# Query-feature and attention-output transposes moved from TensorE to VectorE block transposes with a DRAM round trip

A Trainium2 kernel in Tile, reviewed for correctness before it was run.

## The reference

~~~python
import numpy as np
import jax
import jax.numpy as jnp
def _softmax(x, axis=-1):
    return jax.nn.softmax(x, axis=axis)
def _gelu(x):
    return jax.nn.gelu(x, approximate=True)
def _silu(x):
    return jax.nn.silu(x)
def _sigmoid(x):
    return jax.nn.sigmoid(x)
def _layernorm(x, axis=-1, eps=1e-05):
    m = jnp.mean(x, axis=axis, keepdims=True)
    v = jnp.var(x, axis=axis, keepdims=True)
    return (x - m) / jnp.sqrt(v + eps)
def _scatter_add(tgt, idx, src, axis=0):
    return tgt.at[idx].add(src)
def _segment_sum(src, seg, n):
    return jax.ops.segment_sum(src, seg, n)
kernel_name = 'mk_sandwich_d1_jaxref_r4_263028'
def setup_inputs(seed: int=0):
    np.random.seed(seed)
    _w = jnp.asarray
    def _L0_attn_setup():
        import jax, jax.numpy as jnp
        import numpy as np
        B, S, DM = (2, 512, 512)
        H, KVH, HD = (16, 4, 128)
        REP = H // KVH
        ROPE_BASE = 10000.0
        EPS = 1e-06
        def _rope_tables(seq_len, dim):
            inv_freq = 1.0 / ROPE_BASE ** (jnp.arange(0, dim, 2, dtype=jnp.float32) / dim)
            t = jnp.arange(seq_len, dtype=jnp.float32)
            freqs = jnp.outer(t, inv_freq)
            emb = jnp.concatenate([freqs, freqs], -1)
            return (jnp.cos(emb), jnp.sin(emb))
        def _rotate_half(x):
            d = x.shape[-1] // 2
            return jnp.concatenate([-x[..., d:], x[..., :d]], axis=-1)
        key = jax.random.key(seed)
        k0, k1, k2, k3, k4 = jax.random.split(key, 5)
        w = lambda k, o, i: jax.random.normal(k, (o, i), jnp.float32) * (1.0 / np.sqrt(i))
        return {'x': jax.random.normal(k0, (B, S, DM), jnp.float32), 'Wq': w(k1, H * HD, DM), 'Wk': w(k2, KVH * HD, DM), 'Wv': w(k3, KVH * HD, DM), 'Wo': w(k4, DM, H * HD)}
    _L0_attn_in = _L0_attn_setup()
    def _L0_ffn_setup():
        import jax, jax.numpy as jnp
        import numpy as np
        def _sparsify_2to4(h):
            B, S, I = h.shape
            g = h.reshape(B, S, I // 4, 4)
            a = jnp.abs(g)
            _, idx = jax.lax.top_k(a, 2)
            pos = jnp.arange(4)
            mask = (pos == idx[..., 0:1]) | (pos == idx[..., 1:2])
            return (g * mask.astype(g.dtype)).reshape(B, S, I)
        key = jax.random.key(seed)
        k1, k2, k3, k4 = jax.random.split(key, 4)
        B, S, H, I = (4, 512, 512, 2048)
        x = jax.random.normal(k1, (B, S, H), dtype=jnp.float32)
        w_gate = jax.random.normal(k2, (H, I), dtype=jnp.float32) / np.sqrt(H)
        w_up = jax.random.normal(k3, (H, I), dtype=jnp.float32) / np.sqrt(H)
        w_down = jax.random.normal(k4, (I, H), dtype=jnp.float32) / np.sqrt(I)
        return {'x': x, 'w_gate': w_gate, 'w_up': w_up, 'w_down': w_down}
    _L0_ffn_in = _L0_ffn_setup()
    _d = {'L0_attn_x': _L0_attn_in['x'], 'L0_attn_Wq': _L0_attn_in['Wq'], 'L0_attn_Wk': _L0_attn_in['Wk'], 'L0_attn_Wv': _L0_attn_in['Wv'], 'L0_attn_Wo': _L0_attn_in['Wo'], 'L0_ffn_w_gate': _L0_ffn_in['w_gate'], 'L0_ffn_w_up': _L0_ffn_in['w_up'], 'L0_ffn_w_down': _L0_ffn_in['w_down']}
    _x0 = _d['L0_attn_x']
    _d['L0_attn_x'] = jax.random.normal(jax.random.fold_in(jax.random.key(seed), 1), (2, 1024, 512), dtype=_x0.dtype)
    del _x0
    return _d
def reference(L0_attn_x, L0_attn_Wq, L0_attn_Wk, L0_attn_Wv, L0_attn_Wo, L0_ffn_w_gate, L0_ffn_w_up, L0_ffn_w_down):
    def _L0_attn_ref(x, Wq, Wk, Wv, Wo):
        import jax, jax.numpy as jnp
        import numpy as np
        B, S, DM = (2, 512, 512)
        H, KVH, HD = (16, 4, 128)
        REP = H // KVH
        ROPE_BASE = 10000.0
        EPS = 1e-06
        def _rope_tables(seq_len, dim):
            inv_freq = 1.0 / ROPE_BASE ** (jnp.arange(0, dim, 2, dtype=jnp.float32) / dim)
            t = jnp.arange(seq_len, dtype=jnp.float32)
            freqs = jnp.outer(t, inv_freq)
            emb = jnp.concatenate([freqs, freqs], -1)
            return (jnp.cos(emb), jnp.sin(emb))
        def _rotate_half(x):
            d = x.shape[-1] // 2
            return jnp.concatenate([-x[..., d:], x[..., :d]], axis=-1)
        bsz, seq_len, _ = x.shape
        q = (x @ Wq.T).reshape(bsz, seq_len, H, HD).transpose(0, 2, 1, 3)
        k = (x @ Wk.T).reshape(bsz, seq_len, KVH, HD).transpose(0, 2, 1, 3)
        v = (x @ Wv.T).reshape(bsz, seq_len, KVH, HD).transpose(0, 2, 1, 3)
        cos, sin = _rope_tables(seq_len, HD)
        cos, sin = (cos[None, None], sin[None, None])
        q = q * cos + _rotate_half(q) * sin
        k = k * cos + _rotate_half(k) * sin
        k = jnp.repeat(k, REP, axis=1)
        v = jnp.repeat(v, REP, axis=1)
        qf = jax.nn.elu(q) + 1.0
        kf = jax.nn.elu(k) + 1.0
        qf_t = qf.transpose(2, 0, 1, 3)
        kf_t = kf.transpose(2, 0, 1, 3)
        v_t = v.transpose(2, 0, 1, 3)
        def step(carry, inp):
            state, z = carry
            q_s, k_s, v_s = inp
            state = state + k_s[..., :, None] * v_s[..., None, :]
            z = z + k_s
            num = jnp.einsum('bhe,bhed->bhd', q_s, state)
            den = jnp.einsum('bhe,bhe->bh', q_s, z)[..., None] + EPS
            return ((state, z), num / den)
        init = (jnp.zeros((bsz, H, HD, HD), x.dtype), jnp.zeros((bsz, H, HD), x.dtype))
        _, out = jax.lax.scan(step, init, (qf_t, kf_t, v_t))
        out = out.transpose(1, 0, 2, 3).reshape(bsz, seq_len, H * HD)
        return out @ Wo.T
    def _L0_ffn_ref(x, w_gate, w_up, w_down):
        import jax, jax.numpy as jnp
        import numpy as np
        def _sparsify_2to4(h):
            B, S, I = h.shape
            g = h.reshape(B, S, I // 4, 4)
            a = jnp.abs(g)
            _, idx = jax.lax.top_k(a, 2)
            pos = jnp.arange(4)
            mask = (pos == idx[..., 0:1]) | (pos == idx[..., 1:2])
            return (g * mask.astype(g.dtype)).reshape(B, S, I)
        h = jax.nn.silu(jnp.einsum('bsh,hi->bsi', x, w_gate)) * jnp.einsum('bsh,hi->bsi', x, w_up)
        h_sparse = _sparsify_2to4(h)
        return jnp.einsum('bsi,ih->bsh', h_sparse, w_down)
    x = L0_attn_x
    x = x + _layernorm(_L0_attn_ref(_layernorm(x, axis=-1), L0_attn_Wq, L0_attn_Wk, L0_attn_Wv, L0_attn_Wo), axis=-1)
    x = x + _layernorm(_L0_ffn_ref(_layernorm(x, axis=-1), L0_ffn_w_gate, L0_ffn_w_up, L0_ffn_w_down), axis=-1)
    return x
_drawn_inputs = setup_inputs
def setup_inputs(seed=0):
    import zlib
    import numpy as np
    out = dict(_drawn_inputs(seed))
    spreads = {}
    factors = {}
    for name, (base, spread) in spreads.items():
        noise = np.random.default_rng([zlib.crc32(name.encode()), seed]).standard_normal(out[name].shape)
        drawn = base * np.exp(spread * noise) if base else spread * noise
        out[name] = jnp.asarray(drawn.astype(out[name].dtype))
    for name, factor in factors.items():
        out[name] = (out[name] * factor).astype(out[name].dtype)
    return out
~~~

## The kernel before

This version passed the check below.

~~~python
from contextlib import ExitStack
from functools import partial
import concourse.bass as bass
import concourse.tile as tile
from concourse import mybir
from concourse._compat import with_exitstack
from concourse.masks import make_identity
F32 = mybir.dt.float32
BF16 = mybir.dt.bfloat16
AF = mybir.ActivationFunctionType
ALU = mybir.AluOpType
PSUM = bass.MemoryType.PSUM
P = 128
B, S, DM = 2, 1024, 512
H, KVH, HD = 16, 4, 128
REP = H // KVH
DFF = 2048
NIC = DM // P
NC = S // P
NT = B * NC
NJB = DFF // 512
NM = NT // 4
LN_EPS = 1e-5
DEN_EPS = 1e-6
FACTORS = {1: (0, 0), 2: (1, 1), 3: (4, 2), 4: (2, 6), 5: (6, 3), 6: (3, 4), 7: (5, 5)}
@with_exitstack
def kernel_body(
    ctx: ExitStack,
    tc: tile.TileContext,
    x: bass.AP,
    wq: bass.AP,
    wk: bass.AP,
    wv: bass.AP,
    wo: bass.AP,
    w_gate: bass.AP,
    w_up: bass.AP,
    w_down: bass.AP,
    rope: bass.AP,
    out: bass.AP,
):
    nc = tc.nc
    const = ctx.enter_context(tc.tile_pool(name="const", bufs=1))
    small = ctx.enter_context(tc.tile_pool(name="small", bufs=3))
    dram = ctx.enter_context(tc.tile_pool(name="dram", bufs=1, space=bass.MemoryType.DRAM))
    ident = const.tile([P, P], F32, name="ident")
    make_identity(nc, ident)
    causal = const.tile([P, P], F32, name="causal")
    nc.gpsimd.memset(causal, 1.0)
    nc.gpsimd.affine_select(
        out=causal,
        in_=causal,
        compare_op=ALU.is_ge,
        fill=0.0,
        base=0,
        pattern=[[1, P]],
        channel_multiplier=-1,
    )
    eps = const.tile([P, 1], F32, name="eps")
    nc.gpsimd.memset(eps, LN_EPS)
    gu_dram = [
        [dram.tile([P, 7, 512], F32, name=f"gs{jb}"), dram.tile([P, 7, 512], F32, name=f"us{jb}")]
        for jb in range(NJB)
    ]
    d_dram = dram.tile([P, 7, NJB, 512], F32, name="d_dram")
    wkv_dram = dram.tile([P, 7, 2, 256], F32, name="wkv_dram")
    wq_dram = dram.tile([P, 7, 2, 512], F32, name="wq_dram")
    wo_dram = dram.tile([P, 7, 4, 256], F32, name="wo_dram")
    xf_dram = [dram.tile([P, 7, 2, P], F32, name=f"xf{c}") for c in range(NC)]
    y_dram = [dram.tile([P, B, DM], F32, name=f"y{c}") for c in range(NC)]
    x2_dram = [dram.tile([P, B, DM], F32, name=f"x2_{c}") for c in range(NC)]
    def columns(w, j):
        return w[:, j * 512 : (j + 1) * 512].rearrange("(c p) o -> p c o", p=P)
    def layernorm_scale(src, tag):
        st = small.tile([P, nc.vector.BN_STATS_DIM], F32, tag=f"st{tag}", name="st")
        nc.vector.bn_stats(st, src)
        mv = small.tile([P, nc.vector.BN_AGGR_DIM], F32, tag=f"mv{tag}", name="mv")
        nc.vector.bn_aggr(mv, st)
        sd = small.tile([P, 1], F32, tag=f"sd{tag}", name="sd")
        nc.scalar.activation(sd, mv[:, 1:2], AF.Sqrt, bias=eps)
        rs = small.tile([P, 1], F32, tag=f"rs{tag}", name="rs")
        nc.vector.reciprocal(rs, sd)
        return mv[:, 0:1], rs
    def normalize(dst, src, mean, rs):
        nc.vector.tensor_scalar(dst, src, mean, rs, ALU.subtract, ALU.mult)
    def strassen(pools, shape, product, c11, c12, c22, done):
        psum, keeps = pools
        def bank(name):
            t = psum.tile([P, 512], F32, tag="mm", name=name)
            return t[:, 0 : shape[1] * shape[2]].rearrange("p (h d) -> p h d", d=shape[2])
        def keep(b, name):
            t = keeps.tile(shape, F32, tag="keep", name=name)
            nc.scalar.copy(t, b)
            return t
        b = bank("cb")
        product(b, 1, True)
        s1 = keep(b, "u1")
        yield
        a = bank("ca")
        product(a, 2, True)
        nc.vector.tensor_tensor(c11, s1, a, ALU.add)
        yield
        product(b, 6, False)
        s2 = keep(b, "u2")
        yield
        e = bank("ce")
        product(e, 5, True)
        yield
        product(b, 7, False)
        s3 = keep(b, "u3")
        nc.vector.tensor_tensor(c22, s3, e, ALU.add)
        yield
        product(b, 4, False)
        done(b)
        yield
        product(e, 3, False)
        nc.vector.tensor_tensor(c12, s2, e, ALU.add)
        yield
    def together(*runs):
        live = list(runs)
        while live:
            live = [r for r in live if next(r, live) is not live]
    pool = {}
    half = [P, 2, 256]
    def place(m, tt):
        return tt // 2, 2 * m + tt % 2
    def combinations(t, b11, b12, b21, b22, engine=None):
        nc.vector.tensor_tensor(t[:, 0], b12, b11, ALU.subtract)
        nc.vector.tensor_tensor(t[:, 1], b22, t[:, 0], ALU.subtract)
        nc.vector.tensor_tensor(t[:, 2], b21, t[:, 1], ALU.subtract)
        (engine or nc.gpsimd).tensor_tensor(b12, b22, b12, ALU.subtract)
        return [b11, b21, b22, t[:, 0], t[:, 1], b12, t[:, 2]]
    def load_x2(m):
        xts = []
        for c in range(2 * m, 2 * m + 2):
            t = pool["fx"].tile([P, B, DM], F32, tag="fx", name="fx")
            nc.sync.dma_start(out=t, in_=x2_dram[c])
            xts.append(t)
        return [xts[tt % 2][:, tt // 2, :] for tt in range(4)]
    def ffn_normalize(xts):
        xns = []
        for tt in range(4):
            mean, rs = layernorm_scale(xts[tt], "f")
            xn = pool["ln"].tile([P, NIC, P], F32, tag="ln", name="fxn")
            normalize(xn.rearrange("p c d -> p (c d)"), xts[tt], mean, rs)
            xns.append(xn)
        return xns
    def ffn_input(xns, psum, tag, engine=None):
        xnT = pool["xs"].tile([P, NIC, 4 * P], F32, tag="fxnT", name="fxnT")
        for tt in range(4):
            pt = psum.tile([P, NIC, P], F32, tag=tag, name="psx")
            for j in range(NIC):
                nc.tensor.transpose(pt[:, j, :], xns[tt][:, j, :], ident)
            nc.scalar.copy(xnT[:, :, tt * P : (tt + 1) * P], pt)
        t = pool["xs"].tile([P, 3, 2, 256], F32, tag="fxt", name="fxt")
        return combinations(
            t,
            xnT[:, 0:2, 0:256],
            xnT[:, 0:2, 256:512],
            xnT[:, 2:4, 0:256],
            xnT[:, 2:4, 256:512],
            engine,
        )
    def load_gu(weights, i):
        w = pool["ring"].tile([P, 2, 2, P], F32, tag="gu", name="wgu")
        of = weights[:, FACTORS[i][0], :]
        nc.sync.dma_start(out=w.rearrange("p k j c -> p (k j c)"), in_=of)
        return w
    def project_ffn(load, xf):
        def product(bank, i, start):
            xi = FACTORS[i][1]
            w = load(i)
            for j in range(2):
                for k in range(2):
                    nc.tensor.matmul(
                        bank[:, j, :],
                        w[:, k, j, :],
                        xf[xi][:, k, :],
                        start=(start and j == 0 and k == 0),
                        stop=(j == 1 and k == 1),
                        skip_group_check=True,
                    )
        return product
    def gate(xf, jb, s, psum, load=None):
        def done(g21):
            nc.scalar.activation(s[:, 1::2, 0:256], g21, AF.Silu)
        yield from strassen(
            (psum, pool["keeps"]),
            half,
            project_ffn(load or partial(load_gu, gu_dram[jb][0]), xf),
            s[:, 0::2, 0:256],
            s[:, 0::2, 256:512],
            s[:, 1::2, 256:512],
            done,
        )
        nc.scalar.activation(s[:, 1::2, 256:512], s[:, 1::2, 256:512], AF.Silu)
        nc.scalar.activation(s[:, 0::2, :], s[:, 0::2, :], AF.Silu)
    def up(xf, jb, s, h, psum):
        def done(u21):
            nc.vector.tensor_tensor(h[:, 1::2, 0:256], s[:, 1::2, 0:256], u21, ALU.mult)
        yield from strassen(
            (psum, pool["keeps"]),
            half,
            project_ffn(partial(load_gu, gu_dram[jb][1]), xf),
            h[:, 0::2, 0:256],
            h[:, 0::2, 256:512],
            h[:, 1::2, 256:512],
            done,
        )
    def new_s(name):
        return pool["s"].tile([P, 4, 512], F32, tag="s", name=name)
    def hidden(xf, jb, s=None):
        h = pool["h"].tile([P, 4, 512], F32, tag="h", name="h")
        if s is None:
            s = new_s("s")
            together(gate(xf, jb, s, pool["ps"]), up(xf, jb, s, h, pool["ps"]))
        else:
            together(up(xf, jb, s, h, pool["ps"]))
        nc.vector.tensor_tensor(
            h[:, 1::2, 256:512], s[:, 1::2, 256:512], h[:, 1::2, 256:512], ALU.mult
        )
        nc.vector.tensor_tensor(h[:, 0::2, :], s[:, 0::2, :], h[:, 0::2, :], ALU.mult)
        a = new_s("a")
        for r in range(2):
            nc.scalar.activation(a[:, r::2, :], h[:, r::2, :], AF.Abs)
        g0 = pool["m"].tile([P, 3, 512], BF16, tag="g0", name="g0")
        nc.vector.tensor_tensor(
            g0, a[:, 0:1, :].broadcast_to([P, 3, 512]), a[:, 1:4, :], ALU.is_ge
        )
        g1 = pool["m"].tile([P, 2, 512], BF16, tag="g1", name="g1")
        nc.vector.tensor_tensor(
            g1, a[:, 1:2, :].broadcast_to([P, 2, 512]), a[:, 2:4, :], ALU.is_ge
        )
        g2 = pool["m"].tile([P, 512], BF16, tag="g2", name="g2")
        nc.vector.tensor_tensor(g2, a[:, 2, :], a[:, 3, :], ALU.is_ge)
        n = pool["m"].tile([P, 4, 512], BF16, tag="n", name="n")
        nc.vector.tensor_tensor(n[:, 0, :], g0[:, 0, :], g0[:, 1, :], ALU.add)
        nc.vector.tensor_tensor(n[:, 0, :], n[:, 0, :], g0[:, 2, :], ALU.add)
        nc.vector.tensor_tensor(n[:, 1, :], g1[:, 0, :], g0[:, 0, :], ALU.subtract)
        nc.vector.tensor_tensor(n[:, 1, :], n[:, 1, :], g1[:, 1, :], ALU.add)
        nc.vector.tensor_tensor(n[:, 2, :], g2, g0[:, 1, :], ALU.subtract)
        nc.vector.tensor_tensor(n[:, 2, :], n[:, 2, :], g1[:, 0, :], ALU.subtract)
        nc.vector.tensor_tensor(n[:, 3, :], g2, g1[:, 1, :], ALU.add)
        nc.vector.tensor_tensor(n[:, 3, :], n[:, 3, :], g0[:, 2, :], ALU.add)
        kept = ((2.0, ALU.is_ge), (1.0, ALU.is_ge), (0.0, ALU.is_ge), (1.0, ALU.is_le))
        for r, (count, op) in enumerate(kept):
            nc.vector.scalar_tensor_tensor(
                h[:, r, :], n[:, r, :], count, h[:, r, :], op, ALU.mult
            )
        t = pool["h"].tile([P, 3, 2, 256], F32, tag="ht", name="ht")
        return combinations(
            t, h[:, 0:2, 0:256], h[:, 0:2, 256:512], h[:, 2:4, 0:256], h[:, 2:4, 256:512]
        )
    def down(hf):
        def product(bank, i, start):
            wi, hi = FACTORS[i]
            w = pool["wd"].tile([P, NJB, 2, 256], F32, tag="wd", name="wd")
            nc.sync.dma_start(out=w.rearrange("p b k c -> p b (k c)"), in_=d_dram[:, wi])
            for jb in range(NJB):
                for j in range(2):
                    for k in range(2):
                        nc.tensor.matmul(
                            bank[:, j, :],
                            hf[jb][hi][:, k, j * P : (j + 1) * P],
                            w[:, jb, k, :],
                            start=(start and jb == 0 and j == 0 and k == 0),
                            stop=(jb == NJB - 1 and j == 1 and k == 1),
                            skip_group_check=True,
                        )
        y = pool["y"].tile([P, 4, DM], F32, tag="y", name="y")
        together(
            strassen(
                (pool["ps"], pool["keeps"]),
                half,
                product,
                y[:, 0:2, 0:256],
                y[:, 2:4, 0:256],
                y[:, 2:4, 256:512],
                lambda t: nc.scalar.copy(y[:, 0:2, 256:512], t),
            )
        )
        return y
    def ffn_output(m, tt, xt_, y):
        b, c = place(m, tt)
        mean, rs = layernorm_scale(y, "y")
        yn = pool["ln"].tile([P, DM], F32, tag="ln", name="fyn")
        normalize(yn, y, mean, rs)
        nc.gpsimd.tensor_tensor(yn, xt_, yn, ALU.add)
        nc.sync.dma_start(out=out[b, c * P : (c + 1) * P, :], in_=yn)
    STEPS = 2 * NC
    actx = ctx.enter_context(ExitStack())
    rctx = ctx.enter_context(ExitStack())
    def left(name, bufs, **more):
        return actx.enter_context(
            tc.tile_pool(name=name, bufs=bufs, reuse_waits="tile", **more)
        )
    def right(name, bufs):
        return rctx.enter_context(
            tc.tile_pool(name=name, bufs=bufs, side="right", reuse_waits="tile")
        )
    wo_pool = left("a_wo", 1)
    xp = left("a_x", 3)
    kv = left("a_kv", 2)
    qp = left("a_q", 2)
    ap_ = left("a_o", 1)
    stp = left("a_state", 2)
    ps_mm = left("ps_mm", 3, space=PSUM)
    ps_tr = left("ps_tr", 2, space=PSUM)
    ps_sc = left("ps_sc", 1, space=PSUM)
    ps_nm = left("ps_nm", 1, space=PSUM)
    wp = right("a_w", 1)
    prep = right("prep", 2)
    ln = right("a_ln", 2)
    rawp = right("a_raw", 2)
    def load_x(c):
        t = xp.tile([P, B, DM], F32, tag="x", name="x")
        nc.sync.dma_start(out=t, in_=x[:, c * P : (c + 1) * P, :].rearrange("b p d -> p b d"))
        return t
    def rows(w, first, blocks, col, width):
        return w[first * P : (first + blocks) * P, col : col + width].rearrange(
            "(k p) o -> p k o", p=P
        )
    def kv_quarter(gp, i, k):
        return rows((wk, wv)[i], 2 * k, 2, gp * 256, 256)
    def q_quarter(gp, i, k):
        return rows(wq, 2 * k, 2, (2 * gp + i) * 512, 512)
    def o_quarter(gp, i, k):
        return rows(wo, (2 * gp + k) * 4, 4, i * 256, 256)
    def new_factors(name, blocks, width):
        return (wo_pool if name == "wo" else wp).tile([P, 7, blocks, width], F32, tag=name, name=name)
    def sums(t, engine):
        a11, a12, a22, s2, s4, s3, s1 = (t[:, i] for i in range(7))
        for o, i0, i1, op in (
            (s1, s3, a22, ALU.add),
            (s3, a11, s3, ALU.subtract),
            (s2, s1, a11, ALU.subtract),
            (s4, a12, s2, ALU.subtract),
        ):
            engine.tensor_tensor(o, i0, i1, op)
            yield
    def load_quarters(t, quarter, engines):
        for n, (place, i, k) in enumerate(((0, 0, 0), (1, 0, 1), (5, 1, 0), (2, 1, 1))):
            engines[n % len(engines)].dma_start(out=t[:, place], in_=quarter(0, i, k))
    xt = {0: load_x(0)}
    wkv_sb = new_factors("wkv", 2, 256)
    load_quarters(wkv_sb, kv_quarter, (nc.scalar, nc.sync))
    wq_sb = new_factors("wq", 2, 512)
    load_quarters(wq_sb, q_quarter, (nc.scalar, nc.sync))
    rope_sb = rawp.tile([P, NC, 3, HD // 2], F32, name="rope_sb", bufs=1)
    nc.scalar.dma_start(out=rope_sb, in_=rope.rearrange("(c p) t d -> p c t d", p=P))
    xt[1] = load_x(1)
    wo_sb = new_factors("wo", 4, 256)
    load_quarters(wo_sb, o_quarter, (nc.sync,))
    xt[2] = load_x(2)
    weights = {0: (wkv_sb, wq_sb, wo_sb)}
    def prepare_load(src, view, dst):
        q = prep.tile([P, 4, 512], F32, tag="q", name="wraw")
        for to, of in src(q):
            nc.sync.dma_start(out=to, in_=of)
        return view(q), dst
    def prepare(units):
        loaded = prepare_load(*units[0])
        written = None
        yield
        for n in range(len(units)):
            (a11, a12, a21, a22), dst = loaded
            if written:
                written()
            for k, a in enumerate((a11, a12, a22)):
                nc.sync.dma_start(out=dst(k), in_=a)
            yield
            if n + 1 < len(units):
                loaded = prepare_load(*units[n + 1])
            nc.gpsimd.tensor_tensor(a22, a21, a22, ALU.add)
            nc.gpsimd.tensor_tensor(a21, a11, a21, ALU.subtract)
            yield
            nc.gpsimd.tensor_tensor(a11, a22, a11, ALU.subtract)
            nc.gpsimd.tensor_tensor(a12, a12, a11, ALU.subtract)
            def written(dst=dst, sums=(a11, a12, a21, a22)):
                for k, a in enumerate(sums):
                    nc.sync.dma_start(out=dst(3 + k), in_=a)
            yield
        written()
    def whole(of):
        return lambda q: [(q, of)]
    def quarters(quarter, part):
        def src(q):
            for n, (i, k) in enumerate(((0, 0), (0, 1), (1, 0), (1, 1))):
                of = quarter(1, i, k)[:, part]
                yield q[:, n, :].rearrange("p (k c) -> p k c", c=of.shape[2]), of
        return src
    def view_quarters(q):
        return [q[:, n, :] for n in range(4)]
    def view_gu(q):
        v = q.rearrange("p (h k) (j m c) -> p h k j m c", h=2, j=2, m=2)
        return [v[:, h, :, :, m, :] for m, h in ((0, 0), (0, 1), (1, 0), (1, 1))]
    def view_d(q):
        v = q.rearrange("p (h k) (m c) -> p h k m c", h=2, m=2)
        return [v[:, h, :, m, :] for m, h in ((0, 0), (0, 1), (1, 0), (1, 1))]
    def into_gu(t):
        return lambda n: t[:, n, :].rearrange("p (k j c) -> p k j c", k=2, j=2)
    def into_d(jb):
        return lambda n: d_dram[:, n, jb, :].rearrange("p (k c) -> p k c", k=2)
    def into_part(t, part):
        return lambda n: t[:, n, part]
    def part_of(t, part):
        return lambda n: t[:, n, part].rearrange("p k c -> p (k c)")
    def prepare_all():
        yield from sums(wo_sb, nc.gpsimd)
        units = []
        for quarter, t, parts in (
            (kv_quarter, wkv_dram, (slice(0, 2),)),
            (q_quarter, wq_dram, (slice(0, 1), slice(1, 2))),
            (o_quarter, wo_dram, (slice(0, 2), slice(2, 4))),
        ):
            for part in parts:
                units.append((quarters(quarter, part), view_quarters, part_of(t, part)))
        for jb in range(NJB):
            for i, w in enumerate((w_gate, w_up)):
                units.append((whole(columns(w, jb)), view_gu, into_gu(gu_dram[jb][i])))
        for jb in range(NJB):
            of = w_down[jb * 512 : (jb + 1) * 512, :].rearrange("(p r) o -> p r o", r=4)
            units.append((whole(of), view_d, into_d(jb)))
        yield from prepare(units)
    preparing = prepare_all()
    def transposed(src):
        t = ps_tr.tile([P, 4, P], F32, tag="tr", name="pst")
        for j in range(4):
            nc.tensor.transpose(t[:, j, :], src[:, j, :], ident)
        return t
    xf = {}
    def step_normalize(n):
        xns = []
        for b in range(B):
            mean, rs = layernorm_scale(xt[n][:, b, :], "a")
            normalize(xt[n][:, b, :], xt[n][:, b, :], mean, rs)
            xns.append(xt[n][:, b, :].rearrange("p (c d) -> p c d", c=NIC))
        return xns
    def step_input(n, xns):
        t = ln.tile([P, 7, 2, P], F32, tag="xf", name="xf")
        xf[n] = t
        for b in range(B):
            pt = transposed(xns[b])
            if b == 0:
                nc.scalar.copy(t[:, 0:2].rearrange("p q k d -> p (q k) d"), pt)
            else:
                nc.vector.tensor_tensor(t[:, 3], pt[:, 0:2, :], t[:, 0], ALU.subtract)
                nc.scalar.copy(t[:, 2], pt[:, 2:4, :])
        nc.vector.tensor_tensor(t[:, 4], t[:, 2], t[:, 3], ALU.subtract)
        nc.vector.tensor_tensor(t[:, 5], t[:, 4], t[:, 0], ALU.subtract)
        nc.vector.tensor_tensor(t[:, 6], t[:, 1], t[:, 4], ALU.subtract)
        nc.sync.dma_start(out=xf_dram[n], in_=t)
    def step_input_again(n):
        t = ln.tile([P, 7, 2, P], F32, tag="xf", name="xf")
        nc.sync.dma_start(out=t, in_=xf_dram[n - NC])
        xf[n] = t
    def project(w, x_):
        def product(bank, i, start):
            wi, xi = FACTORS[i]
            for k in range(2):
                nc.tensor.matmul(
                    bank.rearrange("p h d -> p (h d)"),
                    x_[:, xi, k, :],
                    w[:, wi, k, :],
                    start=(start and k == 0),
                    stop=(k == 1),
                    skip_group_check=True,
                )
        return product
    def strassen_a(width, product, c11, c12, c22, done):
        return strassen((ps_mm, qp), [P, width // HD, HD], product, c11, c12, c22, done)
    def features(src, c, dst):
        half = HD // 2
        cos = rope_sb[:, c, 0, :].unsqueeze(1).broadcast_to([P, 8, half])
        nsin = rope_sb[:, c, 1, :].unsqueeze(1).broadcast_to([P, 4, half])
        psin = rope_sb[:, c, 2, :].unsqueeze(1).broadcast_to([P, 4, half])
        u = rawp.tile([P, 4, HD], F32, tag="u", name="u")
        r = rawp.tile([P, 4, HD], F32, tag="r", name="r")
        nc.vector.tensor_tensor(
            u.rearrange("p h (t d) -> p (h t) d", t=2),
            src.rearrange("p h (t d) -> p (h t) d", t=2),
            cos,
            ALU.mult,
        )
        nc.vector.tensor_tensor(r[:, :, 0:half], src[:, :, half:HD], nsin, ALU.mult)
        nc.vector.tensor_tensor(r[:, :, half:HD], src[:, :, 0:half], psin, ALU.mult)
        nc.gpsimd.tensor_tensor(u, u, r, ALU.add)
        nc.scalar.activation(r, u, AF.Relu, scale=-1.0)
        nc.scalar.activation(r, r, AF.Exp, scale=-1.0)
        nc.vector.scalar_tensor_tensor(dst, u, 0.0, r, ALU.max, ALU.add)
    kf, kT, v1, qf = {}, {}, {}, {}
    GROUPS = ((0, 0), (1, 1), (0, 1), (1, 0))
    def kv_products(n):
        c = n % NC
        raw = rawp.tile([P, 4, HD], F32, tag="raw", name="kraw", bufs=4)
        v = kv.tile([P, 4, HD + 1], F32, tag="v1", name="v1")
        nc.gpsimd.memset(v[:, :, HD : HD + 1], 1.0)
        v1[n] = v
        yield from strassen_a(
            256,
            project(weights[n // NC][0], xf[n]),
            raw[:, 0:2, :],
            raw[:, 2:4, :],
            v[:, 2:4, 0:HD],
            lambda t: nc.scalar.copy(v[:, 0:2, 0:HD], t),
        )
        f = kv.tile([P, 4, HD], F32, tag="kf", name="kf")
        features(raw, c, f)
        kf[n] = f
    def k_transposed(n):
        t = kv.tile([P, 4, P], F32, tag="kT", name="kT")
        nc.scalar.copy(t, transposed(kf[n]))
        kT[n] = t
    def q_products(n):
        c = n % NC
        raw = [rawp.tile([P, REP, HD], F32, tag="raw", name="qraw", bufs=4) for _ in range(3)]
        def feature(i, src):
            f = qp.tile([P, REP, HD], F32, tag="qf", name="qf", bufs=3)
            features(src, c, f)
            qf[n, i] = f
        run = strassen_a(
            512,
            project(weights[n // NC][1], xf[n]),
            raw[0],
            raw[2],
            raw[1],
            lambda t: feature(2, t),
        )
        for i, _ in enumerate(run):
            if i == 1:
                feature(0, raw[0])
            elif i == 4:
                feature(1, raw[1])
            elif i == 6:
                feature(3, raw[2])
            yield
    state = {}
    qT, am, o = {}, {}, {}
    def q_transposed(n, i):
        t = qp.tile([P, REP, P], F32, tag="qT", name="qT")
        nc.scalar.copy(t, transposed(qf.pop((n, i))))
        qT[n, i] = t
    def scores(n, i):
        b, j = GROUPS[i]
        sc = ps_sc.tile([P, REP, P], F32, tag="sc", name="sc")
        nc.tensor.matmul(
            sc.rearrange("p h t -> p (h t)"),
            kT[n][:, 2 * b + j, :],
            qT[n, i].rearrange("p h t -> p (h t)"),
            start=True,
            stop=True,
        )
        t = qp.tile([P, REP, P], F32, tag="am", name="am")
        nc.vector.tensor_tensor(
            t, sc, causal.unsqueeze(1).broadcast_to([P, REP, P]), ALU.mult
        )
        am[n, i] = t
    def attend(n, i):
        b, j = GROUPS[i]
        c = n % NC
        v = v1[n][:, 2 * b + j, :]
        nm = ps_nm.tile([P, 2, 512], F32, tag="nm", name="nm")
        nmv = nm[:, :, 0 : 2 * (HD + 1)].rearrange("p i (j d) -> p i j d", j=2)
        q, a = qT.pop((n, i)), am.pop((n, i))
        for h in range(REP):
            dst = nmv[:, h // 2, h % 2, :]
            if c > 0:
                nc.tensor.matmul(dst, q[:, h, :], state[b, j], start=True, stop=False)
            nc.tensor.matmul(dst, a[:, h, :], v, start=(c == 0), stop=True)
        if c < NC - 1:
            ds = nm[:, 0, 2 * (HD + 1) : 3 * (HD + 1)]
            nc.tensor.matmul(ds, kf[n][:, 2 * b + j, :], v, start=True, stop=True)
        den = small.tile([P, 2, 2], F32, tag="den", name="den")
        nc.vector.tensor_scalar_add(den, nmv[:, :, :, HD], DEN_EPS)
        nc.vector.reciprocal(den, den)
        t = qp.tile([P, REP, HD], F32, tag="o", name="o")
        nc.vector.tensor_tensor(
            t.rearrange("p (i j) d -> p i j d", i=2),
            nmv[:, :, :, 0:HD],
            den.unsqueeze(3).broadcast_to([P, 2, 2, HD]),
            ALU.mult,
        )
        o[n, i] = t
        if c < NC - 1:
            new = stp.tile([P, HD + 1], F32, tag=f"s{b}{j}", name="state")
            if c == 0:
                nc.scalar.copy(new, ds)
            else:
                nc.vector.tensor_tensor(new, ds, state[b, j], ALU.add)
            state[b, j] = new
    def heads(t):
        return t.rearrange("p (h d) -> p h d", d=HD)
    later = []
    of = {}
    def factor(n, place, bufs):
        t = ap_.tile([P, REP, P], F32, tag=f"of{place}", name="of", bufs=bufs)
        of[n, place] = t
        return t
    def o_transposed(n, i):
        t = transposed(o.pop((n, i)))
        if i < 3:
            place = (0, 2, 1)[i]
            nc.scalar.copy(factor(n, place, 1 if place == 1 else 2), t)
        else:
            t1, t2, t3, t4 = (factor(n, 3 + k, 1) for k in range(4))
            nc.vector.tensor_tensor(t1, t, of[n, 0], ALU.subtract)
            nc.vector.tensor_tensor(t2, of[n, 2], t1, ALU.subtract)
            t3_engine = nc.gpsimd if n + 1 < STEPS else nc.vector
            t3_engine.tensor_tensor(t3, t2, of[n, 0], ALU.subtract)
            nc.vector.tensor_tensor(t4, of[n, 1], t2, ALU.subtract)
    def o_products(n):
        gp, c = n // NC, n % NC
        w = weights[gp][2]
        def product(bank, i, start):
            wi, xi = FACTORS[i]
            for k in range(4):
                nc.tensor.matmul(
                    bank.rearrange("p h d -> p (h d)"),
                    of[n, xi][:, k, :],
                    w[:, wi, k, :],
                    start=(start and k == 0),
                    stop=(k == 3),
                    skip_group_check=True,
                )
        y = ap_.tile([P, B, DM], F32, tag="y", name="y", bufs=2)
        if gp == 1:
            part = ap_.tile([P, B, DM], F32, tag="part", name="ypart")
            nc.sync.dma_start(out=part, in_=y_dram[c])
            xr = load_x(c)
        yield from strassen_a(
            256,
            product,
            heads(y[:, 0, 0:256]),
            heads(y[:, 1, 0:256]),
            heads(y[:, 1, 256:512]),
            lambda t: nc.scalar.copy(heads(y[:, 0, 256:512]), t),
        )
        if gp == 0:
            later.append(lambda: nc.sync.dma_start(out=y_dram[c], in_=y))
            return
        for b in range(B):
            nc.gpsimd.tensor_tensor(y[:, b, :], y[:, b, :], part[:, b, :], ALU.add)
            mean, rs = layernorm_scale(y[:, b, :], "o")
            normalize(y[:, b, :], y[:, b, :], mean, rs)
            nc.gpsimd.tensor_tensor(xr[:, b, :], xr[:, b, :], y[:, b, :], ALU.add)
        later.append(lambda: nc.sync.dma_start(out=x2_dram[c], in_=xr))
    def load_pass(place, name, blocks, width, of_):
        t = new_factors(name, blocks, width)
        for f in range(7):
            nc.sync.dma_start(out=t[:, f], in_=of_[:, f])
        w = list(weights.get(1, (None,) * 3))
        w[place] = t
        weights[1] = tuple(w)
    def run(g, times):
        for _ in range(times):
            next(g, None)
    def finish(g):
        for _ in g:
            pass
    with tc.manual_schedule(
        engines={mybir.EngineType.PE, mybir.EngineType.Pool, mybir.EngineType.SP}
    ):
        with tc.manual_schedule(engines={mybir.EngineType.DVE}):
            xns = step_normalize(0)
            finish(sums(wkv_sb, nc.vector))
            step_input(0, xns)
            finish(sums(wq_sb, nc.vector))
        finish(kv_products(0))
        qpr = q_products(0)
        xns = step_normalize(1)
        run(qpr, 5)
        step_input(1, xns)
        finish(qpr)
        kvp = kv_products(1)
        run(kvp, 5)
        k_transposed(0)
        finish(kvp)
        q_transposed(0, 0)
        qpr = q_products(1)
        run(qpr, 2)
        scores(0, 0)
        none = iter(())
        for n in range(STEPS):
            more = n + 1 < STEPS
            opr = o_products(n - 1) if n > 0 else none
            def first(i):
                next(preparing, None)
                if i == 1:
                    while later:
                        later.pop()()
                if i < 3:
                    q_transposed(n, i + 1)
                elif more:
                    q_transposed(n + 1, 0)
                if i > 0:
                    o_transposed(n, i - 1)
                elif n > 0:
                    o_transposed(n - 1, 3)
            def second(i):
                attend(n, i)
                if i < 3:
                    scores(n, i + 1)
                elif more:
                    scores(n + 1, 0)
            if n + 3 < NC:
                xt[n + 3] = load_x(n + 3)
            if n == 0:
                first(0)
                run(qpr, 1)
                second(0)
                run(qpr, 1)
                first(1)
                run(qpr, 1)
                xns = step_normalize(2)
                second(1)
                finish(qpr)
                first(2)
                k_transposed(1)
                second(2)
                step_input(2, xns)
                first(3)
                second(3)
                continue
            if not more:
                break
            kvp = kv_products(n + 1)
            qpr = q_products(n + 1)
            first(0)
            run(kvp, 5)
            second(0)
            finish(kvp)
            if n + 1 == NC - 1:
                load_pass(0, "wkv", 2, 256, wkv_dram)
            run(qpr, 2)
            first(1)
            run(qpr, 3)
            if n + 2 < NC:
                xns = step_normalize(n + 2)
            second(1)
            finish(qpr)
            if n + 1 == NC - 1:
                load_pass(1, "wq", 2, 512, wq_dram)
            first(2)
            k_transposed(n + 1)
            if NC <= n + 2 < STEPS:
                step_input_again(n + 2)
            run(opr, 2)
            second(2)
            run(opr, 3)
            first(3)
            if n + 2 < NC:
                step_input(n + 2, xns)
            second(3)
            finish(opr)
            if n == NC:
                load_pass(2, "wo", 4, 256, wo_dram)
        finish(preparing)
        rctx.close()
        for name, bufs in (("ring", 16), ("fx", 4), ("ln", 3), ("xs", 1), ("keeps", 4), ("s", 2)):
            pool[name] = ctx.enter_context(
                tc.tile_pool(name=f"f_{name}", bufs=bufs, side="right", reuse_waits="tile")
            )
        xts = load_x2(0)
        loaded = [
            {i: load_gu(gu_dram[jb][0], i) for i in (1, 2, 6, 5, 7, 4, 3)} for jb in range(2)
        ]
        xns = ffn_normalize(xts)
        first(0)
        second(0)
        run(opr, 2)
        first(1)
        run(opr, 3)
        second(1)
        finish(opr)
        first(2)
        xf = ffn_input(xns, ps_tr, "tr", nc.vector)
        second(2)
        gates = [new_s("s") for _ in range(2)]
        early = [gate(xf, jb, gates[jb], ps_mm, loaded[jb].get) for jb in range(2)]
        run(early[0], 5)
        first(3)
        finish(early[0])
        second(3)
        run(early[1], 3)
        o_transposed(n, 3)
        finish(early[1])
        finish(o_products(n))
        while later:
            later.pop()()
    actx.close()
    def late(name, bufs, **more):
        pool[name] = ctx.enter_context(
            tc.tile_pool(name=f"f_{name}", bufs=bufs, reuse_waits="tile", **more)
        )
    late("wd", 3)
    late("h", 4)
    late("m", 1)
    late("y", 1)
    late("ps", 8, space=PSUM)
    for m in range(NM):
        hf = [hidden(xf, jb, gates.pop(0) if gates else None) for jb in range(NJB)]
        if m + 1 < NM:
            xts_next = load_x2(m + 1)
            xf = ffn_input(ffn_normalize(xts_next), pool["ps"], "mm")
        y = down(hf)
        for tt in range(4):
            ffn_output(m, tt, xts[tt], y[:, tt, :])
        if m + 1 < NM:
            xts = xts_next
def kernel(**inputs):
    import numpy as _np
    import concourse.bacc as _bacc
    import concourse.tile as _tile
    from concourse import mybir as _mybir
    from concourse.bass_utils import run_bass_kernel_spmd as _run
    given = {name: _np.asarray(a) for name, a in inputs.items()}
    def grouped(w):
        return w.reshape(DM, NJB, P, 4).transpose(0, 1, 3, 2).reshape(DM, DFF)
    inv_freq = _np.float32(1.0) / _np.float32(10000.0) ** (
        _np.arange(0, HD, 2, dtype=_np.float32) / _np.float32(HD)
    )
    freqs = _np.outer(_np.arange(S, dtype=_np.float32), inv_freq)
    cos, sin = _np.cos(freqs), _np.sin(freqs)
    laid_out = {
        "x": given["L0_attn_x"],
        "wq": given["L0_attn_Wq"].T,
        "wk": given["L0_attn_Wk"].T,
        "wv": given["L0_attn_Wv"].T,
        "wo": given["L0_attn_Wo"].T,
        "w_gate": grouped(given["L0_ffn_w_gate"]),
        "w_up": grouped(given["L0_ffn_w_up"]),
        "w_down": given["L0_ffn_w_down"],
        "rope": _np.stack([cos, -sin, sin], axis=1),
    }
    nc = _bacc.Bacc("TRN2", target_bir_lowering=False, num_devices=1)
    arrays, args = {}, []
    for name, a in laid_out.items():
        a = _np.ascontiguousarray(a)
        arrays[f"in_{name}_dram"] = a
        args.append(
            nc.dram_tensor(
                f"in_{name}_dram", a.shape, _mybir.dt.from_np(a.dtype), kind="ExternalInput"
            ).ap()
        )
    args.append(
        nc.dram_tensor("out_0_dram", (B, S, DM), _mybir.dt.float32, kind="ExternalOutput").ap()
    )
    with _tile.TileContext(nc) as tc:
        kernel_body(tc, *args)
    r = _run(nc, [arrays], core_ids=[0])
    return r.results[0]["out_0_dram"]
~~~

## The change

The change takes the per-head query and attention-output transposes off TensorE and off the ScalarE PSUM evacuation. `turned` transposes 32x32 blocks on VectorE. `store_blocks` and `load_blocks` then pass the tile through double-buffered DRAM scratch, so that each block lands on its final partitions. Transposed tiles become `[d, token, head]`, and the consuming matmuls slice heads with a stride. The last step has no time to hide the round trip, so its attention output keeps the TensorE path.

~~~diff
--- before.py
+++ after.py
@@ -65,8 +65,12 @@
     wkv_dram = dram.tile([P, 7, 2, 256], F32, name="wkv_dram")
     wq_dram = dram.tile([P, 7, 2, 512], F32, name="wq_dram")
     wo_dram = dram.tile([P, 7, 4, 256], F32, name="wo_dram")
     xf_dram = [dram.tile([P, 7, 2, P], F32, name=f"xf{c}") for c in range(NC)]
+    qb_dram, ob_dram = (
+        [[dram.tile([P, 4 * P], F32, name=f"{of}{k}{i}") for i in range(4)] for k in range(2)]
+        for of in ("qb", "ob")
+    )
     y_dram = [dram.tile([P, B, DM], F32, name=f"y{c}") for c in range(NC)]
     x2_dram = [dram.tile([P, B, DM], F32, name=f"x2_{c}") for c in range(NC)]
     def columns(w, j):
         return w[:, j * 512 : (j + 1) * 512].rearrange("(c p) o -> p c o", p=P)
@@ -426,8 +430,23 @@
         t = ps_tr.tile([P, 4, P], F32, tag="tr", name="pst")
         for j in range(4):
             nc.tensor.transpose(t[:, j, :], src[:, j, :], ident)
         return t
+    def turned(src):
+        t = qp.tile([P, 4, 32, REP], F32, tag="blocks", name="blocks", bufs=3)
+        nc.vector.transpose(
+            out=t.rearrange("p b t h -> p h b t"),
+            in_=src.rearrange("p h (b d) -> p h b d", d=32),
+        )
+        return t
+    def store_blocks(t, to):
+        nc.sync.dma_start(out=to, in_=t.rearrange("p b t h -> p (b t h)"))
+    def load_blocks(t, of_):
+        for b in range(4):
+            nc.sync.dma_start(
+                out=t[b * 32 : (b + 1) * 32].rearrange("d (u t) h -> d u (t h)", u=4),
+                in_=of_.rearrange("(u d) (b e) -> b d u e", u=4, b=4)[b],
+            )
     xf = {}
     def step_normalize(n):
         xns = []
         for b in range(B):
@@ -486,9 +505,9 @@
         nc.gpsimd.tensor_tensor(u, u, r, ALU.add)
         nc.scalar.activation(r, u, AF.Relu, scale=-1.0)
         nc.scalar.activation(r, r, AF.Exp, scale=-1.0)
         nc.vector.scalar_tensor_tensor(dst, u, 0.0, r, ALU.max, ALU.add)
-    kf, kT, v1, qf = {}, {}, {}, {}
+    kf, kT, v1, q_blocks = {}, {}, {}, {}
     GROUPS = ((0, 0), (1, 1), (0, 1), (1, 0))
     def kv_products(n):
         c = n % NC
         raw = rawp.tile([P, 4, HD], F32, tag="raw", name="kraw", bufs=4)
@@ -513,11 +532,11 @@
     def q_products(n):
         c = n % NC
         raw = [rawp.tile([P, REP, HD], F32, tag="raw", name="qraw", bufs=4) for _ in range(3)]
         def feature(i, src):
-            f = qp.tile([P, REP, HD], F32, tag="qf", name="qf", bufs=3)
+            f = qp.tile([P, REP, HD], F32, tag="qf", name="qf", bufs=1)
             features(src, c, f)
-            qf[n, i] = f
+            q_blocks[n, i] = turned(f)
         run = strassen_a(
             512,
             project(weights[n // NC][1], xf[n]),
             raw[0],
@@ -533,26 +552,28 @@
             elif i == 6:
                 feature(3, raw[2])
             yield
     state = {}
-    qT, am, o = {}, {}, {}
-    def q_transposed(n, i):
-        t = qp.tile([P, REP, P], F32, tag="qT", name="qT")
-        nc.scalar.copy(t, transposed(qf.pop((n, i))))
+    qT, am, o, blocks = {}, {}, {}, {}
+    def q_store(n, i):
+        store_blocks(q_blocks.pop((n, i)), qb_dram[n % 2][i])
+    def q_load(n, i):
+        t = qp.tile([P, P, REP], F32, tag="qT", name="qT", bufs=3)
+        load_blocks(t, qb_dram[n % 2][i])
         qT[n, i] = t
     def scores(n, i):
         b, j = GROUPS[i]
-        sc = ps_sc.tile([P, REP, P], F32, tag="sc", name="sc")
+        sc = ps_sc.tile([P, P, REP], F32, tag="sc", name="sc")
         nc.tensor.matmul(
-            sc.rearrange("p h t -> p (h t)"),
+            sc.rearrange("p t h -> p (t h)"),
             kT[n][:, 2 * b + j, :],
-            qT[n, i].rearrange("p h t -> p (h t)"),
+            qT[n, i].rearrange("p t h -> p (t h)"),
             start=True,
             stop=True,
         )
-        t = qp.tile([P, REP, P], F32, tag="am", name="am")
+        t = qp.tile([P, P, REP], F32, tag="am", name="am")
         nc.vector.tensor_tensor(
-            t, sc, causal.unsqueeze(1).broadcast_to([P, REP, P]), ALU.mult
+            t, sc, causal.unsqueeze(2).broadcast_to([P, P, REP]), ALU.mult
         )
         am[n, i] = t
     def attend(n, i):
         b, j = GROUPS[i]
@@ -563,24 +584,27 @@
         q, a = qT.pop((n, i)), am.pop((n, i))
         for h in range(REP):
             dst = nmv[:, h // 2, h % 2, :]
             if c > 0:
-                nc.tensor.matmul(dst, q[:, h, :], state[b, j], start=True, stop=False)
-            nc.tensor.matmul(dst, a[:, h, :], v, start=(c == 0), stop=True)
+                nc.tensor.matmul(dst, q[:, :, h], state[b, j], start=True, stop=False)
+            nc.tensor.matmul(dst, a[:, :, h], v, start=(c == 0), stop=True)
         if c < NC - 1:
             ds = nm[:, 0, 2 * (HD + 1) : 3 * (HD + 1)]
             nc.tensor.matmul(ds, kf[n][:, 2 * b + j, :], v, start=True, stop=True)
         den = small.tile([P, 2, 2], F32, tag="den", name="den")
         nc.vector.tensor_scalar_add(den, nmv[:, :, :, HD], DEN_EPS)
         nc.vector.reciprocal(den, den)
-        t = qp.tile([P, REP, HD], F32, tag="o", name="o")
+        t = qp.tile([P, REP, HD], F32, tag="o", name="o", bufs=1)
         nc.vector.tensor_tensor(
             t.rearrange("p (i j) d -> p i j d", i=2),
             nmv[:, :, :, 0:HD],
             den.unsqueeze(3).broadcast_to([P, 2, 2, HD]),
             ALU.mult,
         )
-        o[n, i] = t
+        if n + 1 < STEPS:
+            blocks[n, i] = turned(t)
+        else:
+            o[n, i] = t
         if c < NC - 1:
             new = stp.tile([P, HD + 1], F32, tag=f"s{b}{j}", name="state")
             if c == 0:
                 nc.scalar.copy(new, ds)
@@ -591,32 +615,37 @@
         return t.rearrange("p (h d) -> p h d", d=HD)
     later = []
     of = {}
     def factor(n, place, bufs):
-        t = ap_.tile([P, REP, P], F32, tag=f"of{place}", name="of", bufs=bufs)
+        t = ap_.tile([P, P, REP], F32, tag=f"of{place}", name="of", bufs=bufs)
         of[n, place] = t
         return t
+    def o_factor(n, i):
+        k = (0, 2, 1, 3)[i]
+        return factor(n, k, 2 if k in (0, 2) else 1)
+    def o_store(n, i):
+        store_blocks(blocks.pop((n, i)), ob_dram[n % 2][i])
+    def o_load(n, i):
+        load_blocks(o_factor(n, i), ob_dram[n % 2][i])
     def o_transposed(n, i):
-        t = transposed(o.pop((n, i)))
-        if i < 3:
-            place = (0, 2, 1)[i]
-            nc.scalar.copy(factor(n, place, 1 if place == 1 else 2), t)
-        else:
-            t1, t2, t3, t4 = (factor(n, 3 + k, 1) for k in range(4))
-            nc.vector.tensor_tensor(t1, t, of[n, 0], ALU.subtract)
-            nc.vector.tensor_tensor(t2, of[n, 2], t1, ALU.subtract)
-            t3_engine = nc.gpsimd if n + 1 < STEPS else nc.vector
-            t3_engine.tensor_tensor(t3, t2, of[n, 0], ALU.subtract)
-            nc.vector.tensor_tensor(t4, of[n, 1], t2, ALU.subtract)
+        nc.scalar.copy(o_factor(n, i).rearrange("p t h -> p h t"), transposed(o.pop((n, i))))
+    def o_sums(n):
+        t1 = of[n, 3]
+        t2, t3, t4 = (factor(n, 4 + k, 1) for k in range(3))
+        nc.vector.tensor_tensor(t1, t1, of[n, 0], ALU.subtract)
+        nc.vector.tensor_tensor(t2, of[n, 2], t1, ALU.subtract)
+        t3_engine = nc.gpsimd if n + 1 < STEPS else nc.vector
+        t3_engine.tensor_tensor(t3, t2, of[n, 0], ALU.subtract)
+        nc.vector.tensor_tensor(t4, of[n, 1], t2, ALU.subtract)
     def o_products(n):
         gp, c = n // NC, n % NC
         w = weights[gp][2]
         def product(bank, i, start):
             wi, xi = FACTORS[i]
             for k in range(4):
                 nc.tensor.matmul(
                     bank.rearrange("p h d -> p (h d)"),
-                    of[n, xi][:, k, :],
+                    of[n, xi][:, :, k],
                     w[:, wi, k, :],
                     start=(start and k == 0),
                     stop=(k == 3),
                     skip_group_check=True,
@@ -673,9 +702,12 @@
         kvp = kv_products(1)
         run(kvp, 5)
         k_transposed(0)
         finish(kvp)
-        q_transposed(0, 0)
+        for i in range(4):
+            q_store(0, i)
+        for i in range(3):
+            q_load(0, i)
         qpr = q_products(1)
         run(qpr, 2)
         scores(0, 0)
         none = iter(())
@@ -686,17 +718,29 @@
                 next(preparing, None)
                 if i == 1:
                     while later:
                         later.pop()()
-                if i < 3:
-                    q_transposed(n, i + 1)
-                elif more:
-                    q_transposed(n + 1, 0)
-                if i > 0:
-                    o_transposed(n, i - 1)
-                elif n > 0:
-                    o_transposed(n - 1, 3)
+                if not more:
+                    if i > 0:
+                        o_transposed(n, i - 1)
+                elif i > 1:
+                    o_load(n, i - 2)
+                if i < 2 and n > 0:
+                    o_load(n - 1, i + 2)
+                    if i == 1:
+                        o_sums(n - 1)
             def second(i):
+                if i < 2 and (n > 0 or i == 1):
+                    q_load(n, i + 2)
+                elif i > 1 and more:
+                    q_load(n + 1, i - 2)
+                if more:
+                    for k in {1: (0,), 2: (1, 2), 3: (3,)}.get(i, ()):
+                        q_store(n + 1, k)
+                if more and i > 0:
+                    o_store(n, i - 1)
+                elif i == 0 and n > 0:
+                    o_store(n - 1, 3)
                 attend(n, i)
                 if i < 3:
                     scores(n, i + 1)
                 elif more:
@@ -781,8 +825,9 @@
         finish(early[0])
         second(3)
         run(early[1], 3)
         o_transposed(n, 3)
+        o_sums(n)
         finish(early[1])
         finish(o_products(n))
         while later:
             later.pop()()
~~~

## The check

The check is the build for the chip, then a run in the instruction-level simulator with its race detector on. The run must end, and the outputs must be finite and agree with the reference within bounds. The ways it can end:

A. it passes
B. a data race: two accesses to the same memory (SBUF, PSUM or DRAM) that nothing orders, a PSUM bank conflict among them
C. a semaphore race: a wait that different increments can meet, or an increment or clear that is not ordered with a wait and can change what the wait sees
D. deadlock or hang: instructions wait on each other for ever, whether the build finds the cycle, the simulator stops, or the run times out
E. NaN or inf turns up in an output or on the way
F. wrong values: finite, but they differ from the reference by more than the check allows
G. a read of memory that was never written or still holds another tile's data, or an access out of bounds
H. the build refuses the kernel: no space, an operand or instruction that the hardware rules do not allow, or a check of the builder such as low-precision accumulation
I. the chip stops the program with an error

## The review, before the run

**Layout.** `turned` writes `t[32u+d, b, t, h] = src[32u+t, h, 32b+d]`. This agrees with the Trainium skill's VectorE page, which describes independently transposed 32x32 blocks.
- The store flattens `(b t h)`. The load selects `b` from `"(u d) (b e) -> b d u e"` and writes partitions `32b..32b+31` as `d u (t h)`.
- The result is `T[32b+d, 32u+t, h] = src[32u+t, h, 32b+d]`, a full transpose with head innermost.
- Four loads of 32 partitions by 512 elements cover the whole tile, so nothing unwritten is read.

**Consumers.** All follow the new order.
- `scores` streams `(t h)`, one 512-column fp32 bank.
- `causal.unsqueeze(2)` indexes `[s, t]`.
- `q[:, :, h]`, `a[:, :, h]` and `of[n, xi][:, :, k]` are 128 columns at step 4.
- `o_sums` computes the old differences, with `t1` formed in place on an identical view.

**Order of store and load.**
- `q_store(n+1, 0)`, `(1, 2)` and `(3,)` fall in `second(1)`, `second(2)` and `second(3)`. The loads follow in `second(2)`, `second(3)`, then the next step's `second(0)` and `second(1)`. Each load comes after its store.
- `o_store(n, i-1)` falls in `second(i)`, or in the next `second(0)` for i=3. Loads follow in `first(2)`, `first(3)`, and the next `first(0)` and `first(1)`.
- Step 0 stores all four query tiles and loads three before the loop; `second(1)` loads the fourth.
- Step 15 calls `o_store(14, 3)` through the `elif`, and `o_load(14, 3)` precedes `o_sums(14)`.
- The DRAM tiles alternate on `n % 2`. The read and rewrite hazards are between tracked tiles, as with `xf_dram` and `y_dram`.

**Slots of `blocks` (3).** In steady state the allocations run o0, q0, q1, o1, q2, q3, o2, o3.
- `second(0)` stores the previous o3. Then o0, q0 and q1 make three live tiles.
- `second(1)` stores q0 and o0. Then o1 and q2 again make three.
- q3 is the fourth, and waits for the store of q1 in `second(2)`, later in program order.
- That store sits on the in-order SP queue behind `prepare` traffic, `o_load(n, 0)`, possibly `load_pass(1, ...)`, `step_input_again(n + 2)` and the output-product loads, then `q_load(n+1, 0)`. None needs q3's transpose: the `wq` reload needs q product matmuls and the earlier `prepare` stores into `wq_dram`, and Pool's add for q3 precedes the blocked transpose.
- VectorE is outside `manual_schedule` here, so it can run other work meanwhile. The earlier kernel's fourth `qf` tile waited forward in the same way.
- Before the loop, q(0,3) waits for `q_store(0, 0)`, whose own transpose is already complete.

**Other slots.**
- `qT` (3): in `second(i)`, tiles i, i+1 and i+2 are live, and i-1 was freed by the previous `attend`.
- `qf` (1) and `o` (1): each is released by the transpose that follows. In step 15 every `o_transposed` precedes the next `attend`.
- `of1` and `of3` to `of6` (1 each) reload only after `finish(opr)` of the preceding output product. `of0` and `of2` have two slots.
- In the tail, SP issues the new loads behind `load_x2` and 14 `load_gu` calls. Those wait only on finished attention and `prepare` work.

**Space.** `a_q` grows from 11 to 12 tiles of 2 KiB. With 32-byte padding, left pools take 115,648 bytes and right pools 96,256, together 211,904. The Trainium skill's SBUF page gives about 208 KiB usable, leaving about 1 KiB. The FFN pools opened at the tail take 94,208 on the right, so they do not raise the peak. PSUM stays at eight banks.

**Operands.** The transpose has three free dimensions, with output steps 1, 128 and 4. That fits the operand encoding, assuming the builder and simulator flatten these views in order. Arithmetic remains fp32.

The place that deserves least trust is the multi-dimensional view in `nc.vector.transpose`, followed by the thin SBUF margin.

Chances: A 80%, B 3%, C 1%, D 5%, E 1%, F 3%, G 1%, H 5%, I 1%.

Forecast: A.

## The result

The version passed the check. It also gave the right result on a Trainium2 chip.

## Which parts matter

Each of these was run through the same check:

- the change without its part at lines 567 to 582 (from `nc.tensor.matmul(dst, q[:, h, :], state[b, j], start=True, stop=False)`) of the kernel before: was refused by the build ("AssertionError: matmul output partition dimension mismatch: expected 4 (lhsT free dimension), but got 128 /   line 890, in kernel: kernel_body(tc, *args) /   line 750, in kernel_body: second(0)")

## Why

The version passed the check and gave the right result on the chip. The one reduced run bears on layout; the rest below is read from the code, and the full pass agrees with it.

**Layout and its consumers.** After `turned`, `store_blocks` and `load_blocks`, a tile is `[d, token, head]`.
- The store writes `p b t h`, and the load takes source block `u`, column block `b` to partitions `32b..32b+31`, token positions `32u..32u+31`. The 32x32 transposes thereby become a full one.
- Every reader must then put the head index last, as in `a[:, :, h]`. With the part holding those slices taken out, the build stopped with "expected 4 (lhsT free dimension), but got 128". The first `attend` has n = 0, so c = 0 and the `q` matmul is skipped. The refused matmul is therefore the one on `a[:, h, :]`, now 4 columns wide.
- A wrong slice there is caught by shape. Swapping `u` and `b` in `load_blocks` would keep every shape and give wrong values (not run).

**The fourth `blocks` tile.** Within a step from n = 1 to n = 14 the tiles come as o0, q0, q1, o1, q2, q3, o2, o3 over three slots (at n = 0, q0 comes before o0).
- When q3 is due, q1, o1 and q2 hold the slots. In code order q3's transpose (waiter, in `finish(qpr)`) precedes the stores of those three (holders, in `second(2)`).
- The wait resolves because nothing on the ordered SP queue ahead of `q_store(n + 1, 1)` needs q3. `{1: (0,), 2: (1, 2), 3: (3,)}` puts q3's own store last.
- With q3's store ahead of the other three, SP would wait for q3's transpose and that transpose for a store behind it: deadlock (not run).

**Round trip order.** Each load follows its store, for example `q_store(n + 1, 0)` in `second(1)` and `q_load(n + 1, 0)` in `second(2)`. The last o tile of a step is stored by `o_store(n - 1, 3)` in the next `second(0)` and loaded in the next `first(1)`. The scratch alternates on `n % 2`, and the accesses are between tracked tiles. The race detector was on and reported nothing.

**The tail.** At n = 15, `run(opr, 2)` comes before `first(1)`, where `o_sums(14)` is traced.
- This is sound because the first two products use `FACTORS` 1 and 2, whose inputs are `of[14, 0]` and `of[14, 1]`. The latter is loaded by `o_load(14, 2)` in `first(0)`.
- The third product uses input 4, made by `o_sums`. One more trip before `first(1)` would have met a missing key while tracing (not run).
- Step 15 keeps `o_transposed`, each call placed before the next `attend`, so the single `o` slot suffices.

**Single-buffered factors.** `of1` and `of3` to `of6` are refilled only in `first(0)`, `first(1)` or later, after `finish(opr)` of the product that read them. `of0` and `of2`, refilled in the loop in `first(2)` and `first(3)` before `finish(opr)`, have two slots; in step 15 `of0` is refilled in `first(1)`, still before `finish(opr)`.

**Space.** The SBUF pools open during attention, `const` and `small` included, sum to 211,904 bytes per partition. The build accepted this, so they fit; it does not show the size of the margin, which was estimated at about 1 KiB.

**Not settled.** No run varied `bufs`, the store order or the `n % 2` alternation, so whether each is necessary is unknown. Nothing shown says whether the kernel became faster.

## On a chip

For this version the chip run was made and gave the right result. A chip run also exercises the timing-dependent parts: a DMA that reads what an earlier DMA wrote is ordered only by a completion semaphore (the Trainium skill's page on DMA), and a same-engine VectorE read after write, such as `turned` reading the tile just written, is not made safe by program order alone (its VectorE page). Here Tile supplies those waits; how many chip runs were made is not shown.

## The review in hindsight

The forecast was right. The deciding step was the slot count for `blocks`: it found that q3 is a fourth tile over three slots, then listed what stands on SP ahead of the releasing store and found nothing that needs q3. The layout derivation was also correct, and the reduced run confirms for the `a` slices in `attend` that the head must be sliced last.

There is one real gap. The review stated that "`o_load(14, 3)` precedes `o_sums(14)`" but did not note that `run(opr, 2)` is traced before both in the tail. That order is safe because `FACTORS[1]` and `FACTORS[2]` take inputs 0 and 1, which are loaded by then; reading `FACTORS` against the tail would have closed the point. The two places named as least trusted, the transpose view and the space margin, both held.

## What to carry to other kernels

When a change moves an index to another axis, visit every reader of that tile: here a stale head slice was refused by the build because 4 is not 128, but equal-sized axes would give no such warning. When work that stayed on chip becomes store, wait and load, recount the slots with all tiles of the tag in code order, and for each tile beyond the count list what stands ahead of the releasing store on its in-order queue. A DMA that reads what another DMA wrote needs the first one's completion, not merely the same queue.
